# A change to a kernel

A Trainium2 kernel in raw Bass. Each change is traced through the code before it is run; then its result is given, and at the end why.

## The inputs

From the reference program:

~~~python
kernel_name = 'mk_prb_d1_jaxref_r4_38bd3c'
_drawn_inputs = setup_inputs
def setup_inputs(seed: int=0):
    np.random.seed(seed)
    _w = jnp.asarray
    def _L0_attn_setup():
        import jax, jax.numpy as jnp
        import numpy as np
        K_FACTOR = 0.5
        key = jax.random.key(seed)
        k1, k2, k3, k4 = jax.random.split(key, 4)
        B, S, H, I = (1, 512, 1024, 2752)
        x = jax.random.normal(k1, (B, S, H), dtype=jnp.float32)
        w_gate = jax.random.normal(k2, (I, H), dtype=jnp.float32) * 0.02
        w_up = jax.random.normal(k3, (I, H), dtype=jnp.float32) * 0.02
        w_down = jax.random.normal(k4, (H, I), dtype=jnp.float32) * 0.02
        return {'x': x, 'w_gate': w_gate, 'w_up': w_up, 'w_down': w_down}
    _L0_attn_in = _L0_attn_setup()
    def _L0_ffn_setup():
        import jax, jax.numpy as jnp
        import numpy as np
        HID, INT, LAT, NE, K = (1024, 2048, 512, 8, 2)
        LN_EPS = 1e-05
        def _layernorm(x, gamma, beta):
            mu = jnp.mean(x, axis=-1, keepdims=True)
            var = jnp.var(x, axis=-1, keepdims=True)
            return (x - mu) * jax.lax.rsqrt(var + LN_EPS) * gamma + beta
        key = jax.random.key(seed)
        ks = jax.random.split(key, 8)
        s = lambda d: 1.0 / np.sqrt(d)
        return {'hidden_states': jax.random.normal(ks[0], (4, 512, HID), jnp.float32), 'gate_w': jax.random.normal(ks[1], (HID, NE), jnp.float32) * s(HID), 'up_w': jax.random.normal(ks[2], (HID, INT), jnp.float32) * s(HID), 'down_w': jax.random.normal(ks[3], (INT, HID), jnp.float32) * s(INT), 'fc1_w': jax.random.normal(ks[4], (HID, LAT), jnp.float32) * s(HID), 'fc2_w': jax.random.normal(ks[5], (LAT, HID), jnp.float32) * s(LAT), 'expert_w': jax.random.normal(ks[6], (LAT, LAT), jnp.float32), 'ln_gamma': jnp.ones((HID,), jnp.float32), 'ln_beta': jnp.zeros((HID,), jnp.float32)}
    _L0_ffn_in = _L0_ffn_setup()
    _d = {'L0_attn_x': _L0_attn_in['x'], 'L0_attn_w_gate': _L0_attn_in['w_gate'], 'L0_attn_w_up': _L0_attn_in['w_up'], 'L0_attn_w_down': _L0_attn_in['w_down'], 'L0_ffn_gate_w': _L0_ffn_in['gate_w'], 'L0_ffn_up_w': _L0_ffn_in['up_w'], 'L0_ffn_down_w': _L0_ffn_in['down_w'], 'L0_ffn_fc1_w': _L0_ffn_in['fc1_w'], 'L0_ffn_fc2_w': _L0_ffn_in['fc2_w'], 'L0_ffn_expert_w': _L0_ffn_in['expert_w'], 'L0_ffn_ln_gamma': _L0_ffn_in['ln_gamma'], 'L0_ffn_ln_beta': _L0_ffn_in['ln_beta']}
    _x0 = _d['L0_attn_x']
    _d['L0_attn_x'] = jax.random.normal(jax.random.fold_in(jax.random.key(seed), 1), (4, 512, 1024), dtype=_x0.dtype)
    del _x0
    return _d
def setup_inputs(seed=0):
    import zlib
    import numpy as np
    out = dict(_drawn_inputs(seed))
    spreads = {'L0_ffn_ln_gamma': (1.0, 0.2), 'L0_ffn_ln_beta': (0.0, 0.1)}
    factors = {}
    for name, (base, spread) in spreads.items():
        noise = np.random.default_rng([zlib.crc32(name.encode()), seed]).standard_normal(out[name].shape)
        drawn = base * np.exp(spread * noise) if base else spread * noise
        out[name] = jnp.asarray(drawn.astype(out[name].dtype))
    for name, factor in factors.items():
        out[name] = (out[name] * factor).astype(out[name].dtype)
    return out
~~~

## The kernel

This version passes the check below. Parts that the changes do not touch are left out, as marked.

~~~python
from collections import namedtuple
from contextlib import ExitStack
import numpy as np
import concourse.bass as bass
from concourse import mybir
F32 = mybir.dt.float32
F32R = mybir.dt.float32r
I32 = mybir.dt.int32
U8 = mybir.dt.uint8
BF16 = mybir.dt.bfloat16
I16 = mybir.dt.int16
ALU = mybir.AluOpType
ACT = mybir.ActivationFunctionType
AX = mybir.AxisListType
P = 128
N = 512
TOKENS, HID = 2048, 1024
# ... lines 18 to 20 left out
TILES = N // P
BLOCKS = TOKENS // N
HK = HID // P
HALF = HK // 2
# ... lines 25 to 41 left out
PAIRS = [(("gate", 0), ("gate", 1)), (("gate", 2), ("gate", 3)), (("gate", GC - 2), ("up", GC - 2)),
         (("up", 0), ("up", 1)), (("up", 2), ("up", 3)),
         (("shared", 0), ("shared", 1)), (("shared", 2), ("shared", 3))]
FAST = [0, 5, 5, 5]
WIDE = [False, True, True, True]
SHARED_PAIRS = [5, 6]
FIRST_PAIRS = 2
UP_PAIR, SPILLED = 2, (3, 4)
PRODUCTS = ["A11 B11", "S2 T2", "A12 B21", "S1 T1", "S4 B22", "S3 T3", "A22 T4"]
# ... lines 51 to 65 left out
_WIDE_STEPS = [*_middle[:2], *_middle[3:5], _middle[2], SHARED_PAIRS[0], *_middle[7:9], SHARED_PAIRS[1], *_last[-2:]]
# ... lines 67 to 75 left out
def products(p):
    return SHARED_PRODUCTS if p in SHARED_PAIRS else PRODUCTS
def _fast_pair(p):
    found = []
    for q, product in enumerate(products(p)):
        right = product.split()[1]
        for k in range(HALF):
# ... lines 83 to 86 left out
            found.append(Granule(("fast", p), HALF * q + k, ("fast", p, q), range(2), k == 0, k == HALF - 1, source))
# ... lines 88 to 90 left out
class Plan:
    def __init__(self, b):
        later = b > 0
        found = _plain(*_tail) if later else []
        for p in range(FAST[b] if later else FIRST_PAIRS):
# ... lines 96 to 102 left out
        if wide:
            found = found[:-sum(n for _, n in steps)]
            for step in _WIDE_STEPS:
                found += _fast_pair(step) if step in SHARED_PAIRS else _plain(*step)
            steps = [step for step in _WIDE_STEPS if step not in SHARED_PAIRS]
        elif later:
            at = [m for m, g in enumerate(found) if g.step in (("shared", 2), ("shared", 3))]
            found[at[0]:at[-1] + 1] = [found[m] for m in sorted(at, key=lambda m: (found[m].k // HALF, m))]
        self.sets = {_tail[0]: 0, **{("gate", c): c % 2 for c in range(2 * FIRST_PAIRS)}}
        self.sets.update({name: s % 2 for s, (name, n) in enumerate(steps, 1 if later else 0)})
        if wide:
            assert [self.sets[name] for name, n in steps] == [1, 0, 1, 0, 1, 0, 1, 0, 1]
# ... lines 115 to 126 left out
        shared_end = end["fast", SHARED_PAIRS[1], 6] if wide else end[("shared", 3)]
# ... lines 128 to 134 left out
        if later:
            del self.read_at[end[_tail[0]] + LAG]
            self.read_at[end[_tail[0]] + FAST_LAG] = _tail[0]
            last = self.fast_end = end["fast", FAST[b] - 1, len(PRODUCTS) - 1]
            self.fast_at = {end["fast", p, q] + FAST_LAG: (p, q) for p in range(FAST[b]) for q in range(len(PRODUCTS))
                            if end["fast", p, q] + FAST_LAG < last + 2}
            self.fast_at.update({last + 2: (FAST[b] - 1, 5), last + 3: (FAST[b] - 1, 6)})
            self.signs_at = {end["fast", p, q] + FAST_LAG + 3: (p, q) for p in range(UP_PAIR) for q in (5, 6)}
            self.signs_at[end["fast", UP_PAIR, 6] + FAST_LAG + 3] = (UP_PAIR, 6)
            first, second = (end["fast", p, 6] for p in SPILLED)
            self.up_signs_at = {first + FAST_LAG + 2: 0, first + FAST_LAG + 4: 1, second + 4: 2, second + 5: 3}
            if wide:
                for p in SHARED_PAIRS:
                    done = end["fast", p, 6]
                    self.fast_at.update({end["fast", p, q] + FAST_LAG: (p, q) for q in range(5)})
                    self.fast_at.update({done: (p, 5), done + 1: (p, 6)})
                for n, p in enumerate(SHARED_PAIRS):
# ... lines 152 to 181 left out
        if wide:
            self.back_at = {end["fast", SHARED_PAIRS[1], q]: [c] for c, q in enumerate((2, 3, 4, 5))}
            read = {("up", c): out0 + at - 1 for c, at in enumerate((-1, 1, 3, 5))}
        elif later:
# ... lines 186 to 190 left out
        self.mask_at = {max(self.search_end + 1 + i, read.get(("up", g), 0) + 1): g
                        for i, g in enumerate(GROUPS[:-1])}
        self.mask_at[out0 + 5 if later else out0 + 3] = GROUPS[-1]
        if wide:
            begun = self.start[("hidden", 3)]
            self.mask_at = dict(zip((begun + 3, begun + 4, out0, out0 + 4, out0 + 7, out0 + 9), GROUPS))
# ... lines 197 to 201 left out
        if later:
            self.turns_after = {out0 + at: turns for at, turns in (WIDE_TURNS if wide else LATER_TURNS).items()}
            self.turned_at = {m + 2: turns for m, turns in self.turns_after.items()}
# ... lines 205 to 243 left out
def bank_of(b, key):
    if key[0] == "fast":
# ... lines 246 to 253 left out
    return 4 * PLANS[b].sets[key[:2]] + key[2]
# ... lines 255 to 259 left out
for _b, _m in STREAM:
# ... lines 261 to 264 left out
    _keys += [("turn", _i) for _i in PLANS[_b].turns_after.get(_m, [])]
# ... lines 266 to 271 left out
def filled(b, key):
    return FILLED[b, key]
# ... lines 274 to 276 left out
def granule_read(eng, granule_used, bank_filled, g):
    b, m = STREAM[g]
    granule = PLANS[b].granules[m]
    if granule.closes:
        eng.wait_ge(bank_filled, filled(b, (*granule.key, granule.tiles[-1])))
    else:
        eng.wait_ge(granule_used, USED[g])
# ... lines 284 to 303 left out
def scalar_his(m):
    return sum(1 for x in range(m + 1) if x not in GPSIMD_HI)
SLOT, BEFORE, LOADS, PHASE = [], [], [], {}
_last, _loads, _next = {}, [0] * (RING + EXTRA), 0
for _g, (_b, _m) in enumerate(STREAM):
    _fast = PLANS[_b].granules[_m].step[0] == "fast"
    _phase = [_p for _p in (0, *SHARED_PAIRS) if PLANS[_b].start.get(("fast", _p, 0)) == _m]
    if _phase:
        _from, PHASE[_b, _phase[0]] = _m, _m
        _order = [(_next + i) % RING for i in range(RING)]
        _place = HALF if _phase[0] in SHARED_PAIRS else RING
# ... lines 315 to 324 left out
    BEFORE.append(_last.get(_s))
# ... lines 326 to 332 left out
for _m, _g in enumerate(FIRST_PLAN.granules):
# ... lines 334 to 337 left out
    RAW_BEFORE.append(_last.get(_s))
# ... lines 339 to 343 left out
LATE_LOADS = [{at + 2 * i: (n, i) for n, (b, at) in LATE_SETS.items() for i in range(4) if b == c} for c in range(BLOCKS)]
LATE_AT = [{at + 11: n for n, (b, at) in LATE_SETS.items() if b == c} for c in range(BLOCKS)]
LATE_STORES = [{at + 14: n for n, (b, at) in LATE_SETS.items() if b == c} for c in range(BLOCKS)]
OWN_SETS = range(FIRST_MIXES, FIRST_MIXES + 3 * HALF)
OWN_FROM = {n: 42 + 10 * i for i, n in enumerate(OWN_SETS)}
OWN_LOADS = {at + i: (n, i) for n, at in OWN_FROM.items() for i in range(4)}
OWN_AT = {at + 7: n for n, at in OWN_FROM.items()}
OWN_STORES = {at + 8: n for n, at in OWN_FROM.items()}
# ... lines 352 to 362 stand in the diff
    return products(p)[q] == VECTOR_LO and p < SPILLED[0]
MIXED, POOL_LO, VECTOR_LOS = [], [], []
_pool, _vector = 0, 0
for _b, _m in STREAM:
# ... lines 367 to 403 left out
def program(nc, x, w_gate, w_up, w_down, up_w, down_w, fc1_w, expert_w, fc2_w, gamma, beta, routed_w, y):
    ctx = ExitStack()
    with ctx:
        def sb(name, shape, dt):
            return ctx.enter_context(nc.sbuf_tensor(name, shape, dt))
        def over(name, shape, dt, offset):
            return nc.alloc_sbuf_tensor_at(name, shape, dt, offset=offset)
        def sem(name):
            return ctx.enter_context(nc.semaphore(name))
        split_w = nc.dram_tensor("split_w", (FIRST_PLAN.count, P, 2, N), F32, kind="Internal").ap()
        mixed_w = nc.dram_tensor("mixed_w", (len(PAIRS) * HALF, 4, P, N), F32, kind="Internal").ap()
# ... lines 415 to 417 left out
        a_at = acc_at + TILES * HID * 4
        u_at = a_at + size
        rows_at = u_at + size
        raw_at = rows_at + 2 * HID * 4
        signs_at = raw_at + RAW * N * 4
        sb("regions", [P, (signs_at + GK * TILES * P - acc_at) // 4], F32)
        acc = over("acc", [P, TILES, HID], F32, acc_at)
        rows = over("rows", [P, 2, HID], F32, rows_at)
# ... lines 426 to 430 left out
        first_latent = [over("latent0", [P, TILES, HID], F32R, acc_at)[:, :, N:], over("latent1", [P, LK, N], F32R, rows_at)]
        later_latent = [over(f"latent{2 + i}", [P, LK, N], F32R, raw_at + i * LK * N * 4) for i in range(2)]
        latent = [first_latent] + [later_latent] * (BLOCKS - 1)
        assert LK == TILES and HID == 2 * N
        expert_raw = over("expert_raw", [P, LK, N], F32, a_at)
        fc2_raw = over("fc2_raw", [P, LK, HID], F32, a_at + LK * N * 4)
        expert = [over(f"expert{i}", [P, LK, N], F32R, a_at + (3 + i) * LK * N * 4) for i in range(2)]
        fc2 = [over(f"fc2_{i}", [P, LK, HID], F32R, u_at + i * LK * HID * 4) for i in range(2)]
# ... lines 439 to 444 left out
        sums_at = {1: (raw_at, raw_at + 8 * N), 2: (rows_at + 4 * HID, rows_at),
# ... lines 446 to 449 left out
        assert 32 * N == TILES * HID * 4
# ... lines 451 to 458 left out
        assert 6 * HALF * 2 * P * 4 <= 2 * HID * 4 + RAW * N * 4 + GK * TILES * P
        shared_own = over("shared_own", [P, 4, N], F32, rows_at)
# ... lines 461 to 465 left out
        gamma_all = sb("gamma_all", [P, HID], F32)
        more_at = nc.sbuf_base - HID * 4
        beta_all = sb("beta_all", [P, HID], F32)
        below = sb("below", [P, GK, P], F32)
        below_of = [over("below_wide", [P, GK, P], F32, u_at + 2 * HALF * 2 * P * 4) if wide else below for wide in WIDE]
        assert GK * P <= 3 * HALF * 2 * P
# ... lines 472 to 478 stand in the diff
        after_at = junk_at + GK * P * 3
        chosen = over("chosen", [P, TILES, 8], F32, after_at)
        picked = over("picked", [P, TILES, 8], F32, after_at + 128)
        runner = over("runner", [P, TILES], F32, after_at + 256)
# ... lines 483 to 494 left out
        place = sb("place", [P, 8], F32)
# ... lines 496 to 531 left out
        up_signed = sem("up_signed")
        units_cut = sem("units_cut")
        units_made = sem("units_made")
        unit_summed = sem("unit_summed")
        unit_sum_hi = sem("unit_sum_hi")
        units_lo = sem("units_lo")
        early_lo = sem("early_lo")
        shared_loaded = sem("shared_loaded")
        shared_mixes = sem("shared_mixes")
        shared_stored = sem("shared_stored")
        rows_loaded = [sem(f"rows_loaded{i}") for i in range(2)]
        consts_loaded = sem("consts_loaded")
        ident_ready = sem("ident_ready")
        hi_ready = sem("hi_ready")
        lo_ready = sem("lo_ready")
        granule_used = sem("granule_used")
        bank_filled = sem("bank_filled")
        bank_emptied = [sem(f"bank_emptied{i}") for i in range(8)]
# ... lines 550 to 565 left out
        masked = sem("masked")
# ... lines 567 to 573 left out
        def words_of(source):
            (kind, i), k = source
            if kind in ("gate", "up"):
                width = N if i < GC - 1 else TAIL + EXPERTS + TAIL
                src = w_gate if kind == "gate" else w_up
                return src[k * P:(k + 1) * P, i * N:i * N + width], width
# ... lines 580 to 598 left out
        def slot_free(eng, g):
            before = BEFORE[g]
            if before is not None:
                granule_read(eng, granule_used, bank_filled, before)
                if before < FIRST_PLAN.count and FIRST_PLAN.granules[before].source in LOADED_AGAIN:
                    eng.wait_ge(split_stored[SLOT[before]], 16 * STORES[before])
        def raw_here(eng, m):
            eng.wait_ge(raw_loaded[RAW_SLOT[m]], 16 * RAW_LOADS[m])
# ... lines 607 to 613 stand in the diff
        def rows_of(t):
            return rows[:, t % 2, :]
        block = ctx.enter_context(nc.Block())
        @block.sync
        def _(sp):
            def load_raw(m):
                granule = FIRST_PLAN.granules[m]
                src, width = words_of(granule.source)
                if granule.source == (("routed", 0), 0):
                    sp.wait_ge(routed_stored, 32)
                sp.dma_start(raw_of(m)[:, 0:width], src).then_inc(raw_loaded[RAW_SLOT[m]], 16)
# ... lines 625 to 628 left out
            def store_mixes(n):
                sp.wait_ge(mixes_made, 4 * n + 4)
                sp.dma_start(mixed_w[n].rearrange("i p n -> p i n"), mixes[n % 2][:, :, :])\
                  .then_inc(mixes_stored[n % 2], 16)
            def load_late_mix(n, i):
# ... lines 634 to 638 left out
                src, width = words_of((PAIRS[p][i // 2], k + i % 2 * HALF))
                sp.dma_start(late_place(n, i), src).then_inc(late_loaded, 16)
            def store_late_mix(n, i):
                sp.wait_ge(late_mixes, 4 * (n - FIRST_MIXES) + 4)
                sp.dma_start(mixed_w[n, i], late_place(n, i)).then_inc(late_stored, 16)
            def load_own_mix(n, i):
# ... lines 645 to 647 left out
                src, width = words_of((PAIRS[p][i // 2], k + i % 2 * HALF))
                sp.dma_start(own[:, i, :], src).then_inc(own_loaded, 16)
            def store_own_mix(n):
                sp.wait_ge(own_mixes, 4 * (n - OWN_SETS[0]) + 4)
# ... lines 652 to 663 stand in the diff
                sp.wait_ge(shared_mixes, 4 * (n - SHARED_SETS[0]) + 4)
                sp.dma_start(mixed_w[n].rearrange("i p n -> p i n"), shared_place(n)[:, :, :]).then_inc(shared_stored, 16)
            def load_norm(b):
                if b == 0:
                    sp.wait_ge(own_stored, 16 * len(OWN_SETS))
                sp.dma_start(gamma_all[:, :], gamma.to_broadcast([P, HID])).then_inc(consts_loaded, 16)
                sp.dma_start(beta_all[:, :], beta.to_broadcast([P, HID])).then_inc(consts_loaded, 16)
            def spill(b, c):
                sp.wait_ge(up_signed, SIGNED.index((b, c)) + 1)
# ... lines 673 to 675 left out
                sp.dma_start(prod[:, 4 * c:4 * c + 4, :, :], spilled_u[c]).then_inc(up_back[c], 16)
            def load_slot(g):
                b, m = STREAM[g]
                granule = PLANS[b].granules[m]
# ... lines 680 to 694 stand in the diff
                    if n < FIRST_MIXES:
                        sp.wait_ge(mixes_stored[n % 2], 16 * (n // 2 + 1))
                    elif n in SHARED_SETS:
                        sp.wait_ge(shared_stored, 16 * (n - SHARED_SETS[0] + 1))
                    elif n in OWN_SETS:
                        sp.wait_ge(own_stored, 16 * (n - OWN_SETS[0] + 1))
                    else:
                        sp.wait_ge(late_stored, 64 * (n - FIRST_MIXES + 1))
                    sp.dma_start(slot_of(g)[:, 1, :].bitcast(F32), mixed_w[n, MIX_PLACE[i]]).then_inc(slot_loaded[SLOT[g]], 16)
                else:
                    width = width_of(granule)
# ... lines 706 to 720 left out
            for t in range(2, TILES):
                sp.wait_ge(bank_filled, FIRST_AT[("token", t - 2)] + 2)
# ... lines 723 to 730 left out
            def other_loads(b, m):
# ... lines 732 to 734 left out
                if m in LATE_STORES[b]:
                    for i in range(4):
                        store_late_mix(LATE_STORES[b][m], i)
                if b == 0 and m in OWN_LOADS:
# ... lines 739 to 749 stand in the diff
                    if m in plan.spill_at:
                        spill(b, plan.spill_at[m])
                    for c in plan.back_at.get(m, []):
                        load_back(b, c)
                for t in range(TILES):
                    if m == plan.residual_load[t]:
                        if t < 2:
                            final = ("fast", SHARED_PAIRS[1], 6, 1) if WIDE[b] else ("shared", 3, TILES - 1)
                            sp.wait_ge(bank_filled, filled(b, final if b else ("routed", 1, TILES - 1)))
                            if b == 1:
                                sp.wait_ge(shared_stored, 16 * len(SHARED_SETS))
                        else:
                            sp.wait_ge(apply_step, b * 4 * TILES + 4 * (t - 1))
                        load_rows(b, t)
                    if m == plan.out1 + LAG + 2 + t:
                        store(b, 0, t)
                    if m == plan.tokens_load[t] and b + 1 < BLOCKS:
                        if t < 2:
                            sp.wait_ge(apply_step, b * 4 * TILES + 4 * (t + 3))
                        else:
                            sp.wait_ge(bank_filled, filled(b, ("token", t - 2, 1)))
# ... lines 771 to 800 left out
        def _(pool):
# ... lines 802 to 822 left out
            def lower_early(b, n):
                at = shared_round(b, n)
                hi, lo = UNIT_SLOT["A11"]
                pool.wait_ge(unit_summed, at * UNIT_SUMS + 1)
                pool.wait_ge(operand_hi, highs(b, "hidden", (2 * n + 1) * TILES))
                pool.tensor_tensor(unit_r[:, lo, :, :], unit_raw[:, lo, :, :], unit_r[:, hi, :, :],
                                   ALU.subtract).then_inc(early_lo, 1)
                hi, lo = SUM_SLOT["S3"]
# ... lines 831 to 836 stand in the diff
                pool.wait_ge(late_loaded, 64 * (n - FIRST_MIXES + 1))
                pool.tensor_tensor(b11, b12, b11, ALU.subtract).then_inc(late_mixes, 1)
                pool.tensor_tensor(b12, b22, b12, ALU.subtract).then_inc(late_mixes, 1)
                pool.wait_ge(late_mixes, at + 1)
                pool.tensor_tensor(b22, b22, b11, ALU.subtract).then_inc(late_mixes, 1)
                pool.wait_ge(late_mixes, at + 3)
                pool.tensor_tensor(b21, b21, b22, ALU.subtract).then_inc(late_mixes, 1)
            for b in range(BLOCKS):
                plan = PLANS[b]
                for m in range(plan.count):
# ... lines 847 to 860 left out
                    if b and POOL_LO[g] > POOL_LO[g - 1]:
                        pool.wait_ge(mixed_hi, MIXED[g])
                        pool.tensor_tensor(slot_of(g)[:, 1, :], slot_of(g)[:, 1, :].bitcast(F32), slot_of(g)[:, 0, :],
                                           ALU.subtract).then_inc(pool_lo, 1)
# ... lines 865 to 870 stand in the diff
                        i, t = plan.hidden_at[m - SQUARE_LAG]
                        pool.wait_ge(operand_hi, highs(b, "hidden", i * TILES + t + 1))
                        n = i % 2 * TILES + t
                        pool.tensor_tensor(squares[:, n, :], squares[:, n, :], squares[:, n, :],
# ... lines 875 to 879 left out
                    if m in plan.gated_at:
                        c = CHUNKS[plan.gated_at[m]]
                        pool.wait_ge(masked, (b * GC + GROUPS.index(c // 4) + 1) * TILES)
# ... lines 883 to 894 left out
        def _(act):
# ... lines 896 to 913 left out
            def turn_tokens(t, fills, b):
                for h in range(2):
                    bank = banks[2 * (t % 2) + h][:, :].rearrange("p (k n) -> p k n", n=P)
                    act.wait_ge(bank_filled, fills[h])
# ... lines 918 to 932 left out
            def read_fast(b, p, q):
                c, d = (name[1] for name in PAIRS[p])
                for j in range(2):
                    key = ("fast", p, q, j)
                    bank, value = emptied(b, key)
                    if q == 0:
                        act.wait_ge(bank_filled, filled(b, key))
# ... lines 940 to 947 left out
            def cut_units(b, n, odd):
# ... lines 949 to 953 left out
                for k in range(HALF):
                    words = banks[bank_of(b, ("hidden", 2 * n + odd, k))][:, :].rearrange("p (h n) -> p h n", h=2)
                    act.wait_ge(bank_filled, filled(b, ("hidden", 2 * n + odd, k)))
                    act.activation(unit_raw[:, 3:6:2, k, :] if odd else unit_raw[:, 1:8:6, k, :], words,
                                   ACT.Relu).then_inc(units_cut, 1)
            def upper_units(b, n, odd):
                for k in range(HALF):
                    act.wait_ge(units_made, shared_round(b, n) * 2 * HALF + odd * HALF + k + 1)
                    hi, words = ((unit_r[:, 2:5:2, k, :], unit_raw[:, 3:6:2, k, :]) if odd else
                                 (unit_r[:, 0, k, :], unit_raw[:, 1, k, :]))
# ... lines 964 to 971 stand in the diff
                at = shared_round(b, n) * UNIT_SUMS
                act.wait_ge(unit_summed, at + UNIT_SUMS - 1)
                for name in ("S2", "S4"):
                    hi, lo = SUM_SLOT[name]
# ... lines 976 to 979 left out
            def read_step(b, name):
# ... lines 981 to 986 left out
                if kind == "routed" and i == 1:
                    act.wait_ge(bank_filled, filled(b, (*name, TILES - 1)))
                for t in range(TILES):
                    bank = bank_of(b, (*name, t))
                    if kind == "gate":
                        act.wait_ge(bank_filled, filled(b, (*name, t)))
# ... lines 993 to 1000 left out
                    if kind == "latent":
                        act.wait_ge(bank_filled, filled(b, (*name, t)))
                        act.activation(latent[b][0][:, t, :], banks[bank][:, :], ACT.Copy).then_inc(operand_hi, 1)
                    if kind == "hidden":
# ... lines 1005 to 1010 left out
                        act.wait_ge(bank_filled, filled(b, (*name, t)))
                        act.activation(squares[:, i % 2 * TILES + t, :], banks[bank][:, :],
                                       ACT.Relu).then_inc(bank_emptied[bank], 1)
                    if kind == "shared":
                        act.wait_ge(bank_filled, filled(b, (*name, t)))
                        act.activation(acc[:, t, i * N:(i + 1) * N], banks[bank][:, :],
                                       ACT.Copy).then_inc(bank_emptied[bank], 1)
                    if kind == "routed":
                        act.wait_ge(bank_filled, filled(b, (*name, t)))
# ... lines 1020 to 1045 left out
            for b in range(BLOCKS):
                plan = PLANS[b]
                for m in range(plan.count):
# ... lines 1049 to 1058 left out
                    if b and m in plan.fast_at and plan.fast_at[m][0] not in SHARED_PAIRS:
# ... lines 1060 to 1081 left out
                    if m in plan.turn_tokens_at and b + 1 < BLOCKS:
                        t = plan.turn_tokens_at[m]
                        turn_tokens(t, [filled(b, ("token", t, h)) for h in range(2)], b + 1)
                    for i in plan.turned_at.get(m, []):
                        c, bank = CHUNKS[i], bank_of(b, ("turn", i))
                        act.wait_ge(bank_filled, filled(b, ("turn", i)))
# ... lines 1088 to 1093 left out
        def _(pe):
# ... lines 1095 to 1101 left out
            def turn_token(t):
                for h in range(2):
# ... lines 1104 to 1106 left out
                    last.then_inc(bank_filled, 1)
            def turn_product(b, i):
# ... lines 1109 to 1113 left out
                last.then_inc(bank_filled, 1)
            def weights_here(b, m):
# ... lines 1116 to 1119 left out
                elif granule.source[0] != "mixed":
                    pe.wait_ge(slot_loaded[SLOT[g]], 16 * LOADS[g])
                elif vector_makes(granule):
# ... lines 1123 to 1125 left out
            def fast_granule(b, m):
# ... lines 1127 to 1131 left out
                if p in SHARED_PAIRS:
                    n = SHARED_PAIRS.index(p)
# ... lines 1134 to 1136 left out
                elif granule.opens and left[0] == "S":
                    pe.wait_ge(sums_lo, sum_count(b, int(left[1]), 1))
                right = [slot_of(AT[b, m])[:, part, :] for part in range(2)]
                for j in range(2):
# ... lines 1141 to 1143 left out
                    if p in SHARED_PAIRS:
                        parts = [part[:, k, columns] for part in unit_parts(left)]
                    elif left[0] == "S":
# ... lines 1147 to 1152 left out
                    if granule.closes:
                        last.then_inc(bank_filled, 1)
                if not granule.closes:
                    last.then_inc(granule_used, 1)
            def granule_product(b, m):
# ... lines 1158 to 1171 left out
                for t in range(TILES):
# ... lines 1173 to 1178 left out
                    elif kind in ("latent", "hidden"):
# ... lines 1180 to 1190 left out
                    if granule.closes:
                        last.then_inc(bank_filled, 1)
# ... lines 1193 to 1197 left out
            for kind, i in FIRST:
# ... lines 1199 to 1204 left out
                else:
                    for k in range(LK):
                        pe.wait_ge(first_lo, 2 * LK + k + 1 if i else 2 * k + 2)
                        for t in range(LK):
# ... lines 1209 to 1212 left out
                            if k == LK - 1:
                                last.then_inc(bank_filled, 1)
            for b in range(BLOCKS):
# ... lines 1216 to 1222 left out
                for m in range(plan.count):
                    if plan.granules[m].key[0] == "fast":
# ... lines 1225 to 1227 left out
                    for i in plan.turns_after.get(m, []):
# ... lines 1229 to 1236 left out
        def _(dve):
            def moments(e, t, src):
                dve.wait_ge(norm_step, 5 * e + 1)
                for h in range(2):
                    dve.bn_stats(stats[:, t, h, :], src[:, h * N:(h + 1) * N]).then_inc(norm_step, 1)
# ... lines 1242 to 1282 left out
            def mix(n):
                b11, b21, b12, b22 = (raw_of(4 * n + i)[:, :] for i in range(4))
# ... lines 1285 to 1289 left out
                dve.tensor_tensor(t1, b12, b11, ALU.subtract).then_inc(mixes_made, 1)
                dve.tensor_tensor(t3, b22, b12, ALU.subtract).then_inc(mixes_made, 1)
                dve.wait_ge(mixes_made, 4 * n + 1)
                dve.tensor_tensor(t2, b22, t1, ALU.subtract).then_inc(mixes_made, 1)
                dve.wait_ge(mixes_made, 4 * n + 3)
                dve.tensor_tensor(t4, b21, t2, ALU.subtract).then_inc(mixes_made, 1)
            def mix_own(n):
                b11, b21, b12, b22 = (own[:, i, :] for i in range(4))
                at = 4 * (n - OWN_SETS[0])
                dve.wait_ge(own_loaded, 64 * (n - OWN_SETS[0] + 1))
                dve.tensor_tensor(b11, b12, b11, ALU.subtract).then_inc(own_mixes, 1)
                dve.tensor_tensor(b12, b22, b12, ALU.subtract).then_inc(own_mixes, 1)
                dve.wait_ge(own_mixes, at + 1)
# ... lines 1303 to 1318 stand in the diff
                    bank = bank_of(b, ("hidden", 2 * n + odd, k))
                    words = banks[bank][:, :].rearrange("p (h n) -> p h n", h=2)
                    out = unit_raw[:, 3:6:2, k, :] if odd else unit_raw[:, 1:8:6, k, :]
                    dve.wait_ge(units_cut, at * 2 * HALF + odd * HALF + k + 1)
                    dve.scalar_tensor_tensor(out=out, in0=words, scalar=0.0, in1=out, op0=ALU.max,
# ... lines 1324 to 1354 left out
            def early_sum(b, n):
                if n == 0:
                    dve.wait_ge(bank_filled, filled(b, ("routed", 1, TILES - 1)))
                dve.tensor_tensor(unit_sums[:, EARLY_RAW, :, :], unit_raw[:, 1, :, :], unit_raw[:, 7, :, :],
                                  ALU.subtract).then_inc(unit_summed, 1)
            def read_shared(b, p, q):
                for j in range(2):
                    bank, value = emptied(b, ("fast", p, q, j))
                    dve.wait_ge(bank_filled, filled(b, ("fast", p, q, j)))
                    if q or p > SHARED_PAIRS[0]:
                        added = ("fast", p, q - 1, j) if q else ("fast", p - 1, 6, j)
# ... lines 1366 to 1368 left out
                    for target in targets:
                        t, i = j + 2 * (target // 20), target % 10 - 1
                        if p == SHARED_PAIRS[0] and q == 0:
# ... lines 1372 to 1376 left out
            def read_fast(b, p, q):
                left, right = (results_of(name) for name in PAIRS[p])
                for j in range(2):
                    key = ("fast", p, q, j)
# ... lines 1381 to 1385 left out
                    dve.wait_ge(bank_filled, filled(b, key))
                    other, other_value = emptied(b, ("fast", p, made_by, j))
# ... lines 1388 to 1410 left out
            def sign_up(b, g):
# ... lines 1412 to 1414 left out
                for j in range(2):
                    for q in (4, 5) if side else (2, 6):
                        bank, value = emptied(b, ("fast", p, q, j))
# ... lines 1418 to 1426 left out
            def read_step(b, name):
# ... lines 1428 to 1442 left out
                for t in range(TILES):
# ... lines 1444 to 1450 left out
                    if kind == "routed" and b and not WIDE[b]:
                        dve.wait_ge(bank_filled, filled(b, key))
# ... lines 1453 to 1457 left out
                    if kind == "shared" and (b == 0 or i > 1):
                        dve.wait_ge(bank_filled, filled(b, key))
# ... lines 1460 to 1463 left out
                    if kind == "up":
                        dve.wait_ge(bank_filled, filled(b, key))
# ... lines 1466 to 1532 left out
            def choose(b):
                at = b * SEARCHES + PICKED + 2 * TILES
                dve.wait_ge(search, at)
                dve.tensor_tensor(chosen[:, :, :], place[:, None, :].to_broadcast([P, TILES, 8]),
# ... lines 1537 to 1553 left out
            def drop_ties(b):
                choose(b)
                dve.drain()
                excess = sum(dve.value_load(ties[q:q + 1, 0:1], min_val=0, max_val=1) for q in range(0, P, 32))
# ... lines 1558 to 1610 left out
            def mask(b, g):
                ks = slice(4 * g, min(4 * g + 4, GK))
                for t in range(TILES):
                    if (b, g) in SIGNED and g < 4:
                        dve.wait_ge(up_back[g], 16 * b)
                    elif (b, g) in SIGNED:
# ... lines 1617 to 1622 left out
                    dve.scalar_tensor_tensor(out=prod[:, ks, t, :], in0=mag[:, ks, t, :], scalar=thr[:, t:t + 1],
                                             in1=prod[:, ks, t, :], op0=ALU.is_ge, op1=ALU.mult)\
                       .then_inc(masked, 1)
            def add_out(b, i):
                for t in range(TILES):
                    bank = bank_of(b, ("out", i, t))
                    dve.wait_ge(bank_filled, filled(b, ("out", i, t)))
# ... lines 1630 to 1646 left out
            def first_copy(h):
                for t in range(LK):
                    dve.wait_ge(bank_filled, FIRST_AT[("weights", h)] + t + 1)
# ... lines 1650 to 1655 left out
            for i in range(8):
                dve.memset(place[:, i:i + 1], float(i - NEAR if i < 7 else 100)).then_inc(constants_set, 1)
# ... lines 1658 to 1668 left out
            for b in range(BLOCKS):
                plan = PLANS[b]
                for m in range(plan.count):
                    g = AT[b, m]
                    if b == 0 and m % 4 == 0 and m // 4 < FIRST_MIXES:
                        mix(m // 4)
                    if b == 0 and m in OWN_AT:
                        mix_own(OWN_AT[m])
                    if VECTOR_LOS[g] > (VECTOR_LOS[g - 1] if g else 0):
# ... lines 1678 to 1685 stand in the diff
                        lower_sums(b, *plan.lower_at[m])
                    if m in plan.early_sum_at:
                        early_sum(b, plan.early_sum_at[m])
                    if b and m in plan.fast_at and plan.fast_at[m][0] in SHARED_PAIRS:
                        read_shared(b, *plan.fast_at[m])
                    elif b and m in plan.fast_at and plan.fast_at[m][1]:
# ... lines 1692 to 1725 left out
                    for t in range(TILES):
                        if m == plan.norm_at[t]:
                            for i in range(2):
                                key = ("fast", SHARED_PAIRS[1], 5 + i, t % 2) if WIDE[b] else ("routed", i, t)
# ... lines 1730 to 1742 left out
                    for i in plan.turned_at.get(m, []):
# ... lines 1744 to 1751 left out
def kernel(**inputs):
    import concourse.bacc as bacc
    from concourse.bass_utils import run_bass_kernel_spmd
    a = {k: np.asarray(v) for k, v in inputs.items()}
    arrays = {
        "x": np.ascontiguousarray(a["L0_attn_x"].reshape(TOKENS, HID)),
# ... lines 1758 to 1763 left out
        "gamma": a["L0_ffn_ln_gamma"].reshape(1, HID), "beta": a["L0_ffn_ln_beta"].reshape(1, HID),
    }
    nc = bacc.Bacc("TRN2", target_bir_lowering=False, num_devices=1)
    args = [nc.dram_tensor(f"{k}_dram", v.shape, F32, kind="ExternalInput").ap() for k, v in arrays.items()]
    y = nc.dram_tensor("y_dram", (TOKENS, HID), F32, kind="ExternalOutput").ap()
    routed_w = nc.dram_tensor("routed_w", (LATENT, HID), F32, kind="Internal").ap()
    program(nc, *args, routed_w, y)
    r = run_bass_kernel_spmd(nc, [{f"{k}_dram": np.ascontiguousarray(v) for k, v in arrays.items()}], core_ids=[0])
    return r.results[0]["y_dram"].reshape(a["L0_attn_x"].shape)
~~~

## The check

Each version is built for the chip and then run in the instruction-level simulator with its race detector on. The run must end, and the outputs must be finite and agree with the reference within bounds. A version can fail by a data race, a semaphore race, a deadlock, NaN or inf, wrong values, a read of memory that it has not written, or a refusal by the build. The simulator fills memory that was never written with NaN and refuses most reads of bytes that still belong to an earlier tile.

## Change 1, to the kernel above

~~~diff
--- before.py
+++ after.py
@@ -352,11 +352,11 @@
 FIRST_NORM_LOAD = 164
 SHARED_SETS = range(SHARED_PAIRS[0] * HALF, (SHARED_PAIRS[1] + 1) * HALF)
 FIRST_SHARED, SECOND_SHARED = SHARED_SETS[:HALF], SHARED_SETS[HALF:]
-SHARED_FROM = [dict(zip(FIRST_SHARED, (148, 158, 176, 192))), dict(zip(SECOND_SHARED, (149, 156, 163, 170)))]
-SHARED_LOADS = [{at + i: [(n, i)] for n, at in SHARED_FROM[0].items() for i in range(4)},
-                {at + i: [(n, 2 * i), (n, 2 * i + 1)] for n, at in SHARED_FROM[1].items() for i in range(2)}]
-SHARED_AT = [{at + 7: n for n, at in SHARED_FROM[0].items()}, {at + 3: n for n, at in SHARED_FROM[1].items()}]
-SHARED_STORES = [{at + 8: n for n, at in SHARED_FROM[0].items()}, {at + 5: n for n, at in SHARED_FROM[1].items()}]
+SHARED_FROM = dict(zip(SHARED_SETS, (148, 150, 159, 161, 200, 208, 212, 216)))
+SHARED_LOADS = {at + i: [(n, 2 * i), (n, 2 * i + 1)] for n, at in SHARED_FROM.items() for i in range(2)}
+SHARED_AT = dict(zip((153, 155, 164, 166, 208, 212, 215, 219), SHARED_SETS))
+SHARED_STORES = dict(zip((156, 158, 167, 169, 210, 214, 218, 222), SHARED_SETS))
+ROWS_SETS = [*FIRST_SHARED[1::2], *SECOND_SHARED[::2]]
 MIX_PLACE = [0, 3, 2, 1]
 def vector_makes(granule):
     _, p, q = granule.key
@@ -472,7 +472,6 @@
         assert nc.sbuf_base == more_at + 2 * HID * 4 + GK * P * 4
         w_more = over("w_more", [P, EXTRA, 2, N], F32R, more_at)
         own = over("own", [P, 4, N], F32, more_at)
-        first_own = over("first_own", [P, 4, N], F32, more_at + 2 * HID * 4)
         junk_at = nc.sbuf_base - GK * P * 4
         junk_v = over("junk_v", [P, GK, P], BF16, junk_at)
         junk_s = over("junk_s", [P, GK, P], U8, junk_at + GK * P * 2)
@@ -607,7 +606,7 @@
         def late_place(n, i):
             return raw_more[:, i, :]
         def shared_place(n):
-            return first_own if n in FIRST_SHARED else shared_own
+            return shared_own if n in ROWS_SETS else own
         def results_of(name):
             kind, c = name
             return (mag if kind == "gate" else prod)[:, 4 * c:4 * c + 4, :, :]
@@ -652,12 +651,16 @@
                 sp.dma_start(mixed_w[n].rearrange("i p n -> p i n"), own[:, :, :]).then_inc(own_stored, 16)
             def load_shared_mix(n, i):
                 p, k = n // HALF, n % HALF
-                if n == FIRST_SHARED[0]:
-                    sp.wait_ge(masked, TILES)
-                elif n != SECOND_SHARED[0]:
-                    sp.wait_ge(shared_stored, 16 * (n - SHARED_SETS[0]))
+                if n in FIRST_SHARED[:2]:
+                    sp.wait_ge(bank_filled, filled(1, ("fast", FAST[1] - 1, len(PRODUCTS) - 1, 1)))
+                elif n in FIRST_SHARED:
+                    sp.wait_ge(shared_stored, 16 * (n - SHARED_SETS[0] - 1))
+                elif n == SECOND_SHARED[0]:
+                    sp.wait_ge(bank_filled, filled(1, ("fast", SHARED_PAIRS[0], 1, 1)))
+                elif n == SECOND_SHARED[1]:
+                    sp.wait_ge(bank_filled, filled(1, ("fast", SHARED_PAIRS[0], len(PRODUCTS) - 1, 1)))
                 else:
-                    sp.wait_ge(bank_filled, filled(1, ("fast", FAST[1] - 1, len(PRODUCTS) - 1, 1)))
+                    sp.wait_ge(shared_stored, 16 * (n - SHARED_SETS[0] - 1))
                 src, width = words_of((PAIRS[p][i // 2], k + i % 2 * HALF))
                 sp.dma_start(shared_place(n)[:, i, :], src).then_inc(shared_loaded, 16)
             def store_shared_mix(n):
@@ -680,15 +683,17 @@
                 slot_free(sp, g)
                 if SLOT[g] >= RING and m < PHASE[b, 0] + RING + EXTRA:
                     sp.wait_ge(apply_step, b * 4 * TILES)
-                    if b == 1:
-                        sp.wait_ge(shared_stored, 16 * len(FIRST_SHARED))
                 for n, p in enumerate(SHARED_PAIRS):
                     if WIDE[b] and SLOT[g] >= RING and m in range(PHASE[b, p], PHASE[b, p] + RING + EXTRA):
                         if n == 0:
                             sp.wait_ge(search, b * SEARCHES + searched(COUNTS - 1) + NV)
                             sp.wait_ge(counted, (b + 1) * (COUNTS + 1) * NS)
+                            if b == 1:
+                                sp.wait_ge(shared_stored, 16 * len(FIRST_SHARED))
                         else:
                             sp.wait_ge(masked, (b * GC + 1) * TILES)
+                            if b == 1:
+                                sp.wait_ge(shared_stored, 16 * len(SHARED_SETS))
                 if granule.source[0] == "mixed":
                     _, p, k, i = granule.source
                     n = p * HALF + k
@@ -739,11 +744,11 @@
                     load_own_mix(*OWN_LOADS[m])
                 if b == 0 and m in OWN_STORES:
                     store_own_mix(OWN_STORES[m])
-                if b < 2:
-                    for n, i in SHARED_LOADS[b].get(m, []):
+                if b == 1:
+                    if m in SHARED_STORES:
+                        store_shared_mix(SHARED_STORES[m])
+                    for n, i in SHARED_LOADS.get(m, []):
                         load_shared_mix(n, i)
-                    if m in SHARED_STORES[b]:
-                        store_shared_mix(SHARED_STORES[b][m])
                 if m == (plan.norm_load if b else FIRST_NORM_LOAD):
                     load_norm(b)
                 if b:
@@ -831,6 +836,16 @@
                 pool.wait_ge(unit_sum_hi, at * UNIT_HIS + 1)
                 pool.tensor_tensor(unit_sums_r[:, lo, :, :], unit_sums[:, EARLY_RAW, :, :], unit_sums_r[:, hi, :, :],
                                    ALU.subtract).then_inc(early_lo, 1)
+            def mix_shared(n):
+                b11, b21, b12, b22 = (shared_place(n)[:, i, :] for i in range(4))
+                at = 4 * (n - SHARED_SETS[0])
+                pool.wait_ge(shared_loaded, 64 * (n - SHARED_SETS[0] + 1))
+                pool.tensor_tensor(b11, b12, b11, ALU.subtract).then_inc(shared_mixes, 1)
+                pool.tensor_tensor(b12, b22, b12, ALU.subtract).then_inc(shared_mixes, 1)
+                pool.wait_ge(shared_mixes, at + 1)
+                pool.tensor_tensor(b22, b22, b11, ALU.subtract).then_inc(shared_mixes, 1)
+                pool.wait_ge(shared_mixes, at + 3)
+                pool.tensor_tensor(b21, b21, b22, ALU.subtract).then_inc(shared_mixes, 1)
             def late_mix(n):
                 b11, b21, b12, b22 = (late_place(n, i) for i in range(4))
                 at = 4 * (n - FIRST_MIXES)
@@ -865,6 +880,8 @@
                     if m in SUMS_LO_AT[b]:
                         for j in range(2):
                             sum_lo(b, SUMS_LO_AT[b][m], j)
+                    if b == 1 and m in SHARED_AT:
+                        mix_shared(SHARED_AT[m])
                     if m in plan.units_lo_at:
                         lower_early(b, plan.units_lo_at[m])
                     if m - SQUARE_LAG in plan.hidden_at:
@@ -964,8 +981,8 @@
                     act.activation(hi, words, ACT.Copy).then_inc(operand_hi, 1)
             def upper_early_sum(b, n):
                 act.wait_ge(unit_summed, shared_round(b, n) * UNIT_SUMS + 1)
-                if b == 1 and n == 0:
-                    act.wait_ge(shared_stored, 16 * len(SHARED_SETS))
+                if b == 1:
+                    act.wait_ge(shared_stored, 16 * (len(FIRST_SHARED) + (HALF - 1 if n else 0)))
                 act.activation(unit_sums_r[:, SUM_SLOT["S3"][0], :, :], unit_sums[:, EARLY_RAW, :, :],
                                ACT.Copy).then_inc(unit_sum_hi, 1)
             def upper_late_sums(b, n):
@@ -1303,16 +1320,6 @@
                 dve.tensor_tensor(b22, b22, b11, ALU.subtract).then_inc(own_mixes, 1)
                 dve.wait_ge(own_mixes, at + 3)
                 dve.tensor_tensor(b21, b21, b22, ALU.subtract).then_inc(own_mixes, 1)
-            def mix_shared(n):
-                b11, b21, b12, b22 = (shared_place(n)[:, i, :] for i in range(4))
-                at = 4 * (n - SHARED_SETS[0])
-                dve.wait_ge(shared_loaded, 64 * (n - SHARED_SETS[0] + 1))
-                dve.tensor_tensor(b11, b12, b11, ALU.subtract).then_inc(shared_mixes, 1)
-                dve.tensor_tensor(b12, b22, b12, ALU.subtract).then_inc(shared_mixes, 1)
-                dve.wait_ge(shared_mixes, at + 1)
-                dve.tensor_tensor(b22, b22, b11, ALU.subtract).then_inc(shared_mixes, 1)
-                dve.wait_ge(shared_mixes, at + 3)
-                dve.tensor_tensor(b21, b21, b22, ALU.subtract).then_inc(shared_mixes, 1)
             def make_units(b, n, odd):
                 at = shared_round(b, n)
                 for k in range(HALF):
@@ -1678,8 +1685,6 @@
                         dve.wait_ge(mixed_hi, MIXED[g])
                         dve.tensor_tensor(slot_of(g)[:, 1, :], slot_of(g)[:, 1, :].bitcast(F32), slot_of(g)[:, 0, :],
                                           ALU.subtract).then_inc(vector_lo, 1)
-                    if b < 2 and m in SHARED_AT[b]:
-                        mix_shared(SHARED_AT[b][m])
                     if m in plan.units_at:
                         make_units(b, *plan.units_at[m])
                     if m in plan.lower_at:
~~~

### Trace

1. The diff, in order.
   - Constants: `SHARED_FROM`, `SHARED_LOADS`, `SHARED_AT` and `SHARED_STORES` become single tables for block 1, and `ROWS_SETS` is new. Sets 20 to 27 are affected (`SHARED_PAIRS = [5, 6]`, `HALF = 4`).
   - `first_own` goes. `shared_place` now picks `shared_own` (over `rows`) or `own` (over `gamma_all` and `beta_all`).
   - `load_shared_mix` gets new waits on `bank_filled` and `shared_stored`.
   - `load_slot`: the `shared_stored` waits move from phase 0 to the two shared phases.
   - `other_loads` runs only at b == 1, with stores ahead of loads.
   - `mix_shared` moves from the vector engine to the pool engine.
   - `upper_early_sum` gets new `shared_stored` values.

2. Placement. `FIRST_SHARED` is 20..23 and `SECOND_SHARED` is 24..27, so `ROWS_SETS` is [21, 23, 24, 26]. Sets 20, 22, 25 and 27 use `own`. Size: `own` is 4 * 512 * 4 = 8192 bytes, and gamma plus beta is 2 * 1024 * 4 = 8192. `rows` is 2 * 1024 * 4 = 8192 bytes, the same as `shared_own`. No tile is added, so space is unchanged.

3. Timetable by m in block 1, from the zips.
   - Loads (two transfers per m): 20 at 148, 149; 21 at 150, 151; 22 at 159, 160; 23 at 161, 162; 24 at 200, 201; 25 at 208, 209; 26 at 212, 213; 27 at 216, 217.
   - Mixes on the pool: 153, 155, 164, 166, 208, 212, 215, 219.
   - Stores: 156, 158, 167, 169, 210, 214, 218, 222.

4. Are the first loads safe against earlier users of `own` and `rows`? Both wait `filled(1, ("fast", FAST[1] - 1, len(PRODUCTS) - 1, 1))`, the last bank of pair 4's last product. Matmuls complete in program order on the tensor engine, so its reads of the extra slots in `w_more` and of the sums in `rows` are over. That wait closes it for the tensor engine's reads. Any sums that other engines still read there lie in unprinted lines.

5. Is the pool legal for the arithmetic? `mix_shared` uses `tensor_tensor` subtract on SBUF float32 only, with no PSUM operand. Its dependent steps are separated by `pool.wait_ge(shared_mixes, at + 1)` and `at + 3`. The first subtract writes b11, reading b12. The second overwrites b12 without a wait, as it did in the vector version, which passes the check. The order matches the removed vector version and the neighbouring `late_mix`. Legal.

6. `shared_loaded`: does `pool.wait_ge(shared_loaded, 64 * (n - SHARED_SETS[0] + 1))` still identify its transfers? For n = 20 the value is 64. Each load carries `.then_inc(shared_loaded, 16)`, and set 20 has four, totalling 64. Set 21's four loads increment the same semaphore.
   - What holds set 21's loads back? For n = 21, `if n in FIRST_SHARED[:2]` takes the same `bank_filled` wait as set 20. That value is already met when set 20 was issued. No printed wait there names `shared_loaded`, `shared_mixes` or `shared_stored`.
   - So at m = 150 and 151 the queue can issue set 21 while set 20 is still landing. Eight transfers then feed one count, and 64 can be reached by a mixture of both sets.

7. Could queue order rescue step 6? The Trainium skill's DMA page says completion is not FIFO per issuing engine, and that two DMAs in flight on one semaphore can fill each other's count; it calls for one semaphore per in-flight slot. Issue order on the sync queue therefore does not help. Between m = 149 and 150 there may be slot loads with waits on the tensor engine's progress, but those count granules, not these transfers. The old code had each following set wait `16 * (n - SHARED_SETS[0])` on `shared_stored`, so the earlier set had been loaded, mixed and stored before the next load. For 24, a late start in block 1 did the same duty in time. The change removes that chain between 20 and 21.

8. Consequence. The pool can pass 64 with part of set 20 absent, read `own` in `b12` and `b11`, and also overwrite bytes that a load still writes. A data race hides behind the wait, but the ambiguous wait is the root and is visible first.

9. `shared_stored`: the same question. Store 20 is issued at 156 after `shared_mixes` >= 4, and store 21 at 158 after >= 8. Neither waits for the other store. Load 22 at 159 waits `16 * (22 - 20 - 1)` = 16. With both stores in flight, increments of store 21 can meet part of the 16 while store 20 still reads `own`. That is a second wait of the same kind. Load 23 waits 32, the full sum of both stores issued so far, so it is sound.

10. Later sets. Load 24 waits `("fast", 5, 1, 1)` and load 25 waits pair 5's last product. Load 26 waits 16 * 5 = 80. Store 25 is issued only at 214, after load 26 at 212, so 80 is the full sum then. Load 27 waits 96 at 216, before store 26 at 218, also full. But `shared_loaded`: the pool's mix of 24 waits 320 at m = 208, while set 25's loads at 208 need only the `bank_filled` wait. The count may be shared again if set 24 is late. The mix of 25 waits 384, and set 26's loads at 212 depend only on store 24. A third and fourth instance are possible.

11. `upper_early_sum`: n = 0 waits 16 * 4 = 64, all first stores. n = 1 waits 16 * (4 + 3) = 112, the stores of 24, 25 and 26, which covers both `rows` sets of the second half. Load 27 waits only 96, so if store 27 at 222 is issued before 26's store ends, it can contribute increments towards 112. That would be another ambiguous wait. Whether the summed slots overlap sets 24 and 26 for `upper_late_sums` depends on the unprinted slot map.

12. Deadlock: the sync queue issues stores ahead of loads at each m, and the mix of each set precedes its store in m. The slot loads wait `shared_stored` 64 and 128; whether those are issued after m = 169 and 222 depends on the unprinted lookahead. The printed lines show no cycle.

13. Weighing. The arithmetic, sizes and first-use gates hold. The sets are now double-buffered in space (`own` and `shared_own`), but `shared_loaded` and `shared_stored` remain single counters. By contrast `mixes_stored[n % 2]`, `rows_loaded` and `slot_loaded` are split per slot in this kernel. The first fault met is the pool's wait for 64 on `shared_loaded`, which set 21's loads can help to meet; the 16 on `shared_stored` follows. It does not depend on timing for a detector that looks at ordering. The forecast is a semaphore race, with a data race on `own` as the less likely label.

Verdict before the run: it fails with a semaphore race (chance of passing: 13 in 100).

### Result

The version failed with a semaphore race.

~~~text
SemaphoreRace: Pool (I-4029) waits for semaphore $156 shared_loaded >= 64, which can be met by SP (I-1345) (incremented it to 16), SP (I-1347) (incremented it to 32), SP (I-1351) (incremented it to 48), SP (I-1353) (incremented it to 64) and also by SP (I-1351) (incremented it to 48), SP (I-1353) (incremented it to 64), SP (I-1357) (incremented it to 80), SP (I-1359) (incremented it to 96): on hardware the wait may pass after either.
~~~

## Trying a fix

Step 6 found it: Pool's wait for 64 belongs to set 20, yet SP (I-1357) and (I-1359), likely set 21's first transfers, bring `shared_loaded` to 80 and 96. Counters split between `own` and `shared_own` also cure steps 9 to 11.

~~~diff
--- before.py
+++ after.py
@@ -536,7 +536,7 @@
         units_lo = sem("units_lo")
         early_lo = sem("early_lo")
-        shared_loaded = sem("shared_loaded")
+        shared_loaded = [sem(f"shared_loaded{i}") for i in range(2)]
         shared_mixes = sem("shared_mixes")
-        shared_stored = sem("shared_stored")
+        shared_stored = [sem(f"shared_stored{i}") for i in range(2)]
         rows_loaded = [sem(f"rows_loaded{i}") for i in range(2)]
         consts_loaded = sem("consts_loaded")
@@ -608,4 +608,6 @@
         def shared_place(n):
             return shared_own if n in ROWS_SETS else own
+        def shared_turn(n):
+            return int(n in ROWS_SETS), (n - SHARED_SETS[0]) // 2
         def results_of(name):
             kind, c = name
@@ -652,19 +654,20 @@
             def load_shared_mix(n, i):
                 p, k = n // HALF, n % HALF
+                side, turn = shared_turn(n)
                 if n in FIRST_SHARED[:2]:
                     sp.wait_ge(bank_filled, filled(1, ("fast", FAST[1] - 1, len(PRODUCTS) - 1, 1)))
-                elif n in FIRST_SHARED:
-                    sp.wait_ge(shared_stored, 16 * (n - SHARED_SETS[0] - 1))
                 elif n == SECOND_SHARED[0]:
                     sp.wait_ge(bank_filled, filled(1, ("fast", SHARED_PAIRS[0], 1, 1)))
                 elif n == SECOND_SHARED[1]:
                     sp.wait_ge(bank_filled, filled(1, ("fast", SHARED_PAIRS[0], len(PRODUCTS) - 1, 1)))
-                else:
-                    sp.wait_ge(shared_stored, 16 * (n - SHARED_SETS[0] - 1))
+                if turn:
+                    sp.wait_ge(shared_stored[side], 16 * turn)
                 src, width = words_of((PAIRS[p][i // 2], k + i % 2 * HALF))
-                sp.dma_start(shared_place(n)[:, i, :], src).then_inc(shared_loaded, 16)
+                sp.dma_start(shared_place(n)[:, i, :], src).then_inc(shared_loaded[side], 16)
             def store_shared_mix(n):
                 sp.wait_ge(shared_mixes, 4 * (n - SHARED_SETS[0]) + 4)
-                sp.dma_start(mixed_w[n].rearrange("i p n -> p i n"), shared_place(n)[:, :, :]).then_inc(shared_stored, 16)
+                side, turn = shared_turn(n)
+                sp.dma_start(mixed_w[n].rearrange("i p n -> p i n"), shared_place(n)[:, :, :])\
+                  .then_inc(shared_stored[side], 16)
             def load_norm(b):
                 if b == 0:
@@ -690,9 +693,11 @@
                             sp.wait_ge(counted, (b + 1) * (COUNTS + 1) * NS)
                             if b == 1:
-                                sp.wait_ge(shared_stored, 16 * len(FIRST_SHARED))
+                                for stored in shared_stored:
+                                    sp.wait_ge(stored, 8 * len(FIRST_SHARED))
                         else:
                             sp.wait_ge(masked, (b * GC + 1) * TILES)
                             if b == 1:
-                                sp.wait_ge(shared_stored, 16 * len(SHARED_SETS))
+                                for stored in shared_stored:
+                                    sp.wait_ge(stored, 8 * len(SHARED_SETS))
                 if granule.source[0] == "mixed":
                     _, p, k, i = granule.source
@@ -701,5 +706,6 @@
                         sp.wait_ge(mixes_stored[n % 2], 16 * (n // 2 + 1))
                     elif n in SHARED_SETS:
-                        sp.wait_ge(shared_stored, 16 * (n - SHARED_SETS[0] + 1))
+                        side, turn = shared_turn(n)
+                        sp.wait_ge(shared_stored[side], 16 * (turn + 1))
                     elif n in OWN_SETS:
                         sp.wait_ge(own_stored, 16 * (n - OWN_SETS[0] + 1))
@@ -763,5 +769,6 @@
                             sp.wait_ge(bank_filled, filled(b, final if b else ("routed", 1, TILES - 1)))
                             if b == 1:
-                                sp.wait_ge(shared_stored, 16 * len(SHARED_SETS))
+                                for stored in shared_stored:
+                                    sp.wait_ge(stored, 8 * len(SHARED_SETS))
                         else:
                             sp.wait_ge(apply_step, b * 4 * TILES + 4 * (t - 1))
@@ -840,5 +847,6 @@
                 b11, b21, b12, b22 = (shared_place(n)[:, i, :] for i in range(4))
                 at = 4 * (n - SHARED_SETS[0])
-                pool.wait_ge(shared_loaded, 64 * (n - SHARED_SETS[0] + 1))
+                side, turn = shared_turn(n)
+                pool.wait_ge(shared_loaded[side], 64 * (turn + 1))
                 pool.tensor_tensor(b11, b12, b11, ALU.subtract).then_inc(shared_mixes, 1)
                 pool.tensor_tensor(b12, b22, b12, ALU.subtract).then_inc(shared_mixes, 1)
@@ -983,5 +991,5 @@
                 act.wait_ge(unit_summed, shared_round(b, n) * UNIT_SUMS + 1)
                 if b == 1:
-                    act.wait_ge(shared_stored, 16 * (len(FIRST_SHARED) + (HALF - 1 if n else 0)))
+                    act.wait_ge(shared_stored[1], 16 * (HALF if n else HALF // 2))
                 act.activation(unit_sums_r[:, SUM_SLOT["S3"][0], :, :], unit_sums[:, EARLY_RAW, :, :],
                                ACT.Copy).then_inc(unit_sum_hi, 1)
~~~

Each place takes four sets, and the next load there waits for the previous store, so every count of 64 or 16 is closed before another increment. The rows counter reaches 32 and 64 before ACT reuses `rows`. Two extra semaphores should fit. The remaining risks are a left-out use of the old counters, a slot load issued before its store, and a hidden data race over `rows`; success is moderately likely. Chance of passing: 72 in 100.

The patched version deadlocked.

~~~text
DeadlockException: Deadlock detected!
simulate(): machine quiescent with 34 timeline(s) still parked — deadlock:
  core 0 I-12855: parked on SemWait { wait: SyncWait { sync_type: semaphore, id: 142, ant_name: Some("pool_lo"), wait_mode: sem_ge_imm, wait_value: Some(85), wait_reg: None }, receive_overhead_ns: 12 }
  core 0 I-1616: parked on SemWait { wait: SyncWait { sync_type: semaphore, id: 159, ant_name: Some("shared_stored0"), wait_mode: sem_ge_imm, wait_value: Some(64), wait_reg: None }, receive_overhead_ns: 0 }
  core 0 I-21701: parked on SemWait { wait: SyncWait { sync_type: semaphore, id: 177, ant_name: Some("operand_hi"), wait_mode: sem_ge_imm, wait_value: Some(75), wait_reg: None }, receive_overhead_ns: 7 }
  core 0 I-21703: parked on DeviceAcquire { device: Engine { engine: DVE, component: WAIT_STAGE }, role: OTHER, parts: DeviceParts { mask: 65535, mode: 0 } }
[cut]
~~~

### A second try, on top of the first

The semaphore race is gone; a deadlock that it hid now shows. The cut message parks I-1616 on `shared_stored0` >= 64. Only the sync queue waits there, and its fourth `own` store is set 27's, at m = 222. That store was therefore not yet issued: the shared-phase wait for all sets, or set 27's slot read, stands ahead of it in the queue. `pool_lo` >= 85 likely starves behind it. The unsplit count of 128 had the same order. The new timetable set this off by ending at 222. Set 25 in `own` must await pair 5, so the second half goes entirely through `rows`, free after product 1, with stores at 195 to 210. Then `w_more` needs no second-half wait; `rows` counts to 96.

~~~diff
--- before.py
+++ after.py
@@ -353,9 +353,9 @@
 SHARED_SETS = range(SHARED_PAIRS[0] * HALF, (SHARED_PAIRS[1] + 1) * HALF)
 FIRST_SHARED, SECOND_SHARED = SHARED_SETS[:HALF], SHARED_SETS[HALF:]
-SHARED_FROM = dict(zip(SHARED_SETS, (148, 150, 159, 161, 200, 208, 212, 216)))
+SHARED_FROM = dict(zip(SHARED_SETS, (148, 150, 159, 161, 190, 195, 200, 205)))
 SHARED_LOADS = {at + i: [(n, 2 * i), (n, 2 * i + 1)] for n, at in SHARED_FROM.items() for i in range(2)}
-SHARED_AT = dict(zip((153, 155, 164, 166, 208, 212, 215, 219), SHARED_SETS))
-SHARED_STORES = dict(zip((156, 158, 167, 169, 210, 214, 218, 222), SHARED_SETS))
-ROWS_SETS = [*FIRST_SHARED[1::2], *SECOND_SHARED[::2]]
+SHARED_AT = dict(zip((153, 155, 164, 166, 193, 198, 203, 208), SHARED_SETS))
+SHARED_STORES = dict(zip((156, 158, 167, 169, 195, 200, 205, 210), SHARED_SETS))
+ROWS_SETS = [*FIRST_SHARED[1::2], *SECOND_SHARED]
 MIX_PLACE = [0, 3, 2, 1]
 def vector_makes(granule):
@@ -609,5 +609,6 @@
             return shared_own if n in ROWS_SETS else own
         def shared_turn(n):
-            return int(n in ROWS_SETS), (n - SHARED_SETS[0]) // 2
+            mates = [s for s in SHARED_SETS if (s in ROWS_SETS) == (n in ROWS_SETS)]
+            return int(n in ROWS_SETS), mates.index(n)
         def results_of(name):
             kind, c = name
@@ -659,6 +660,4 @@
                 elif n == SECOND_SHARED[0]:
                     sp.wait_ge(bank_filled, filled(1, ("fast", SHARED_PAIRS[0], 1, 1)))
-                elif n == SECOND_SHARED[1]:
-                    sp.wait_ge(bank_filled, filled(1, ("fast", SHARED_PAIRS[0], len(PRODUCTS) - 1, 1)))
                 if turn:
                     sp.wait_ge(shared_stored[side], 16 * turn)
@@ -697,7 +696,4 @@
                         else:
                             sp.wait_ge(masked, (b * GC + 1) * TILES)
-                            if b == 1:
-                                for stored in shared_stored:
-                                    sp.wait_ge(stored, 8 * len(SHARED_SETS))
                 if granule.source[0] == "mixed":
                     _, p, k, i = granule.source
@@ -769,6 +765,5 @@
                             sp.wait_ge(bank_filled, filled(b, final if b else ("routed", 1, TILES - 1)))
                             if b == 1:
-                                for stored in shared_stored:
-                                    sp.wait_ge(stored, 8 * len(SHARED_SETS))
+                                sp.wait_ge(shared_stored[1], 16 * len(ROWS_SETS))
                         else:
                             sp.wait_ge(apply_step, b * 4 * TILES + 4 * (t - 1))
@@ -991,5 +986,5 @@
                 act.wait_ge(unit_summed, shared_round(b, n) * UNIT_SUMS + 1)
                 if b == 1:
-                    act.wait_ge(shared_stored[1], 16 * (HALF if n else HALF // 2))
+                    act.wait_ge(shared_stored[1], 16 * (len(ROWS_SETS) if n else HALF // 2))
                 act.activation(unit_sums_r[:, SUM_SLOT["S3"][0], :, :], unit_sums[:, EARLY_RAW, :, :],
                                ACT.Copy).then_inc(unit_sum_hi, 1)
~~~

Every second-half store is now issued by m = 210, twelve steps sooner than before, and each load in `rows` waits for the preceding store there, so both counters stay unambiguous. No tile or semaphore is added. The risks rest on left-out lines: where pair 5 begins against m = 190, how far the slot loads run ahead, and whether another engine still reads `rows` then. A pass is somewhat more likely than a failure. Chance of passing: 60 in 100.

The patched version passed the check.

The run confirms that the split counters, the earlier timetable and the dropped shared-phase wait for all sets together clear both the race and the deadlock; the patched version was not run on a chip. The patch cures the fault. It gives up alternating places in the second half: sets 24 to 27 go one after another through `rows`. "each load in `rows` waits for the preceding store" fails for set 21, the first there. The second try names two waits for 64 on `shared_stored0`; the wait before `load_rows` in block 1 was a third. How far slot loads run ahead was a guess at left-out lines.

## Why change 1 failed

The deciding rule comes from the message, and the Trainium skill's DMA page supports it: completion is not FIFO per issuing engine, and two DMAs in flight on one semaphore were seen to leave stale data. Before the change, most sets' loads waited for every earlier store, `16 * (n - SHARED_SETS[0])`; set 24 had no such wait, and the removed phase-0 wait in `load_slot` likely covered it.

The deadlock has its own rule: an in-order queue must issue a store ahead of any wait in that queue that counts it. Moving all the second half's stores to m = 210 or earlier and dropping the shared-phase wait for all eight sets restored that order; the run does not show whether either alone would have done so.

A chip could mix and store half-loaded weights; that is not run.

The trace in hindsight. The forecast was right. Step 6 decided it and holds, as does the rule on completion order that step 7 supplies. Step 1's "`other_loads` runs only at b == 1" holds only for its shared loads and stores, since the own loads there still run at b == 0. Step 7's "a late start in block 1 did the same duty in time" is a guess: timing orders nothing, and the removed `load_slot` lines held a wait for `16 * len(FIRST_SHARED)`, likely the real protection. Step 10 is incomplete: the mix of 22 (192) was exposed too, by loads of 23. The `shared_stored` waits that steps 9 and 11 call ambiguous are not in the message; the patched version has neither, since it counts stores per place. Step 12 saw no cycle in the printed lines, but asked the right question: whether the slot loads' waits come after m = 222. The first try's deadlock showed that a wait for the last store came before it. Which wait that was, and whether the slots of steps 4 and 11 overlap as feared, still rests on left-out lines.

To carry over. When a change lets loads into two buffers overlap, check for each wait on a shared DMA semaphore whether a later buffer's increments can make up its count, because issue order on the queue does not order completion. Then check that no wait in a queue stands ahead of the store in that queue that it counts.
